# A change to a kernel

A Trainium2 kernel in raw Bass. Each change is traced through the code before it is run; then its result is given, and at the end why.

## The inputs

From the reference program:

~~~python
kernel_name = 'mk_seq_preln_d4_jaxref_r8_6b16f7'
~~~

The reference program's inputs, by name, type and shape:

~~~text
L0_attn_x: float32 [8, 512, 128]
L0_attn_Wq: float32 [128, 128]
L0_attn_Wk: float32 [128, 64]
L0_attn_Wv: float32 [128, 64]
L0_attn_memory: float32 [64, 64]
L0_attn_memory_norm: float32 [64]
L0_attn_memory_weight: float32 [1]
L0_ffn_gate_v: float32 [8, 128]
L0_ffn_gate_g: float32 [8]
L0_ffn_gate_b: float32 [8]
L0_ffn_w1_v: float32 [8, 512, 128]
L0_ffn_w1_g: float32 [8, 512]
L0_ffn_b1: float32 [8, 512]
L0_ffn_w2_v: float32 [8, 128, 512]
L0_ffn_w2_g: float32 [8, 128]
L0_ffn_b2: float32 [8, 128]
L1_attn_qK: float32 [128, 128]
L1_attn_qV: float32 [128, 128]
L1_attn_kK: float32 [128, 128]
L1_attn_kV: float32 [128, 128]
L1_attn_vK: float32 [128, 128]
L1_attn_vV: float32 [128, 128]
L1_attn_pK: float32 [128, 128]
L1_attn_pV: float32 [128, 128]
L1_attn_fK: float32 [512, 128]
L1_attn_fV: float32 [512, 128]
L1_ffn_Wg: float32 [128, 6]
L1_ffn_bg: float32 [6]
L1_ffn_W1: float32 [6, 128, 256]
L1_ffn_b1: float32 [6, 256]
L1_ffn_W2: float32 [6, 256, 128]
L1_ffn_b2: float32 [6, 128]
L2_attn_fw_in_w: float32 [512, 128]
L2_attn_fw_conv_w: float32 [256, 1, 4]
L2_attn_fw_conv_b: float32 [256]
L2_attn_fw_xproj_w: float32 [40, 256]
L2_attn_fw_dt_w: float32 [256, 8]
L2_attn_fw_dt_b: float32 [256]
L2_attn_fw_Alog: float32 [256, 16]
L2_attn_fw_Dp: float32 [256]
L2_attn_fw_out_w: float32 [128, 256]
L2_attn_bw_in_w: float32 [512, 128]
L2_attn_bw_conv_w: float32 [256, 1, 4]
L2_attn_bw_conv_b: float32 [256]
L2_attn_bw_xproj_w: float32 [40, 256]
L2_attn_bw_dt_w: float32 [256, 8]
L2_attn_bw_dt_b: float32 [256]
L2_attn_bw_Alog: float32 [256, 16]
L2_attn_bw_Dp: float32 [256]
L2_attn_bw_out_w: float32 [128, 256]
L2_attn_proj_w: float32 [128, 256]
L2_attn_proj_b: float32 [128]
L2_attn_ln_w: float32 [128]
L2_attn_ln_b: float32 [128]
L2_ffn_gate_W: float32 [128, 8]
L2_ffn_W1: float32 [8, 128, 64]
L2_ffn_b1: float32 [8, 64]
L2_ffn_W2: float32 [8, 64, 128]
L2_ffn_b2: float32 [8, 128]
L2_ffn_Ws1: float32 [128, 64]
L2_ffn_bs1: float32 [64]
L2_ffn_Ws2: float32 [64, 128]
L2_ffn_bs2: float32 [128]
L2_ffn_route_scale: float32 []
L3_attn_Wq: float32 [128, 128]
L3_attn_Wk: float32 [128, 128]
L3_attn_Wv: float32 [128, 128]
L3_ffn_gate_w: float32 [16, 128]
L3_ffn_expert_bias: float32 [16]
L3_ffn_w_gate: float32 [16, 128, 128]
L3_ffn_w_up: float32 [16, 128, 128]
L3_ffn_w_down: float32 [16, 128, 128]
L3_ffn_shared_gate_w: float32 [128, 128]
L3_ffn_shared_up_w: float32 [128, 128]
L3_ffn_shared_down_w: float32 [128, 128]
~~~

## The kernel

This version passes the check below. Parts that the changes do not touch are left out, as marked.

~~~python
from contextlib import ExitStack
import concourse.bass as bass
from concourse import mybir
F32 = mybir.dt.float32
BF16 = mybir.dt.bfloat16
ALU = mybir.AluOpType
ACT = mybir.ActivationFunctionType
AX = mybir.AxisListType
P = 128
NB = 8
L = 512
T = NB * L
NT = T // P
TC = L // P
D = 128
# ... lines 16 to 20 left out
def chunk(c):
    return bass.ds(c * L, L)
# ... lines 23 to 31 left out
def stage_setup(nc, S, inp, fs):
    pending, clears = S.pending, S.clears
    S.pending, S.clears, S.n_cleared = [], [], len(clears)
    with nc.Block() as block:
# ... lines 36 to 44 left out
        def _(dve):
# ... lines 46 to 51 left out
            for sem, count in S.setup_primes + [p for f in fs.values() for p in f.primes]:
# ... lines 53 to 73 left out
def layer_norm(nc, S, src, dst, aside=None, affine=None):
# ... lines 75 to 77 left out
    S.pending, S.clears, S.primes = [], [], []
# ... lines 79 to 81 left out
    shifted = S.sem(f"ln_shifted{call}") if affine is not None else None
    with ExitStack() as ctx:
        def sb(name, shape, dt=F32):
            return ctx.enter_context(nc.sbuf_tensor(f"ln_{name}{call}", shape, dt))
        sq = [sb(f"sq{k}", [P, L]) for k in range(2)]
        parts, rows = sb("parts", [P, 96], BF16), sb("rows", [96, P], BF16)
        rest, std, v, rstd = (sb(n, [P, NT]) for n in ("rest", "std", "v", "rstd"))
        ring = ctx.enter_context(nc.psum_tensor(f"ln_ring{call}", [P, 4, L], F32))
        var = ctx.enter_context(nc.psum_tensor(f"ln_var{call}", [P, NT], F32))
        turned = ctx.enter_context(nc.psum_tensor(f"ln_turned{call}", [96, P], F32))
# ... lines 92 to 100 left out
        def _(pe):
            def means(c):
                pe.wait_ge(S.ln_centered, base + c + 1)
                nc.tensor.matmul(ring[:, c % 4, :], S.mean_w[:, :], src[:, chunk(c)],
# ... lines 105 to 121 left out
            nc.tensor.matmul(turned[:, :], parts[:, :], S.ident_b[:, :], start=True, stop=True).then_inc(S.ln_turned, 1)
# ... lines 123 to 131 left out
        def _(dve):
            for sem, count in primes:
                dve.sem_inc(sem, count)
            for c in range(NB):
                dve.wait_ge(S.ln_mean, base + c + 1)
                nc.vector.tensor_tensor(dst[:, chunk(c)], src[:, chunk(c)], ring[:, c % 4, :],
                                        ALU.subtract).then_inc(S.ln_centered, 1)
                if aside is not None:
# ... lines 140 to 142 left out
            nc.vector.tensor_scalar(v[:, :], var[:, :], EPS, None, ALU.add)
# ... lines 144 to 146 left out
            chain(nc.vector.tensor_scalar(v[:, :], v[:, :], -0.5, 1.5, ALU.mult, ALU.add))
            chain(nc.vector.tensor_tensor(rstd[:, :], rstd[:, :], v[:, :], ALU.mult))
            chain(nc.vector.tensor_copy(parts[:, 0:NT], rstd[:, :]))
            chain(nc.vector.tensor_tensor(rest[:, :], rstd[:, :], parts[:, 0:NT], ALU.subtract))
            nc.vector.tensor_copy(parts[:, SELW:SELW + NT], rest[:, :]).then_inc(S.ln_split, 1)
            dve.wait_ge(S.ln_split, call + 1)
            nc.vector.tensor_tensor(parts[:, 2 * SELW:2 * SELW + NT], rest[:, :], parts[:, SELW:SELW + NT],
                                    ALU.subtract).then_inc(S.ln_rstd, 1)
            dve.wait_ge(S.ln_turned, call + 1)
            nc.vector.tensor_copy(rows[:, :], turned[:, :]).then_inc(S.ln_rows, 1)
            def add_shifted(c):
                dve.wait_ge(shifted, c + 1)
                nc.vector.tensor_tensor(S.x[:, chunk(c)], S.x[:, chunk(c)], dst[:, chunk(c)], ALU.add)
            for c in range(NB):
                dve.wait_ge(S.ln_spread, base + c + 1)
                nc.vector.tensor_tensor(dst[:, chunk(c)], dst[:, chunk(c)], ring[:, c % 4, :],
                                        ALU.mult).then_inc(S.ln_normed, 1)
                if affine is not None and c >= 2:
                    add_shifted(c - 2)
            if affine is not None:
                add_shifted(NB - 2)
                add_shifted(NB - 1)
            if aside is not None:
                aside.vector(dve, NB)
        @block.scalar
        def _(act):
            for c in range(NB):
                act.wait_ge(S.ln_centered, base + c + 5)
                act.wait_ge(S.ln_var, base + c + 1)
                nc.scalar.activation(sq[c % 2][:, :], dst[:, chunk(c)], ACT.Square).then_inc(S.ln_squared, 1)
            act.wait_ge(S.ln_var, base + NB + 2)
            nc.scalar.activation(std[:, :], var[:, :], ACT.Sqrt, bias=S.eps[:, 0:1]).then_inc(S.ln_std, 1)
            if aside is not None:
                aside.scalar(act)
            if affine is not None:
                gain, offset = affine
                for c in range(NB):
                    act.wait_ge(S.ln_normed, base + c + 5)
                    nc.scalar.activation(dst[:, chunk(c)], dst[:, chunk(c)], ACT.Identity, bias=offset, scale=gain
                                         ).then_inc(shifted, 1)
        @block.gpsimd
        def _(pool):
# ... lines 189 to 192 left out
            if aside is not None:
                aside.gpsimd(pool)
def layer_norm_twice(nc, S, src, once, twice):
# ... lines 196 to 198 left out
    S.pending, S.primes = [], []
    clears, S.clears = S.clears, []
# ... lines 201 to 204 left out
    with ExitStack() as ctx:
        def sb(name, shape, dt=F32):
            return ctx.enter_context(nc.sbuf_tensor(f"ln2_{name}{call}", shape, dt))
# ... lines 208 to 210 left out
        rest = sb("rest", [P, 2, NT])
        std, v, rstd = sb("std", [P, 2, NT]), sb("v", [P, 2, NT]), sb("rstd", [P, 2, NT])
        ring = ctx.enter_context(nc.psum_tensor(f"ln2_ring{call}", [P, 4, L], F32))
        var = ctx.enter_context(nc.psum_tensor(f"ln2_var{call}", [P, NT], F32))
        turned = ctx.enter_context(nc.psum_tensor(f"ln2_turned{call}", [96, 2, P], F32))
# ... lines 216 to 224 left out
        def _(pe):
            def means(c):
                pe.wait_ge(S.ln_centered, base + c + 1)
                nc.tensor.matmul(ring[:, c % 4, :], S.mean_w[:, :], src[:, chunk(c)],
# ... lines 229 to 245 left out
            for j in range(2):
                last = nc.tensor.matmul(turned[:, j, :], parts[:, j, :], S.ident_b[:, :], start=True, stop=True)
# ... lines 248 to 259 left out
        def _(dve):
# ... lines 261 to 263 left out
            for c in range(NB):
                dve.wait_ge(S.ln_mean, base + c + 1)
                nc.vector.tensor_tensor(once[:, chunk(c)], src[:, chunk(c)], ring[:, c % 4, :],
# ... lines 267 to 269 left out
            nc.vector.tensor_scalar(v[:, 0, :], var[:, :], EPS, None, ALU.add)
            nc.vector.tensor_scalar(v[:, 1, :], var[:, :], 1.0 + EPS, EPS * EPS, ALU.mult, ALU.add)
# ... lines 272 to 274 left out
            chain(nc.vector.tensor_scalar(v[:, :, :], v[:, :, :], -0.5, 1.5, ALU.mult, ALU.add))
            chain(nc.vector.tensor_tensor(rstd[:, :, :], rstd[:, :, :], v[:, :, :], ALU.mult))
            chain(nc.vector.tensor_copy(parts[:, :, 0:NT], rstd[:, :, :]))
            chain(nc.vector.tensor_tensor(rest[:, :, :], rstd[:, :, :], parts[:, :, 0:NT], ALU.subtract))
            nc.vector.tensor_copy(parts[:, :, SELW:SELW + NT], rest[:, :, :]).then_inc(S.ln_split, 1)
            dve.wait_ge(S.ln_split, call + 1)
            nc.vector.tensor_tensor(parts[:, :, 2 * SELW:2 * SELW + NT], rest[:, :, :], parts[:, :, SELW:SELW + NT],
                                    ALU.subtract).then_inc(S.ln_rstd, 1)
            dve.wait_ge(S.ln_turned, call + 1)
            nc.vector.tensor_copy(rows[:, :, :], turned[:, :, :]).then_inc(S.ln_rows, 1)
            for c in range(NB):
                dve.wait_ge(S.ln_spread, base + c + 1)
                nc.vector.tensor_tensor(twice[:, chunk(c)], once[:, chunk(c)], ring[:, 2 * (c % 2) + 1, :], ALU.mult)
                nc.vector.tensor_tensor(once[:, chunk(c)], once[:, chunk(c)], ring[:, 2 * (c % 2), :],
                                        ALU.mult).then_inc(S.ln_normed, 1)
        @block.scalar
        def _(act):
            for c in range(NB):
                act.wait_ge(S.ln_centered, base + c + 5)
                act.wait_ge(S.ln_var, base + c + 1)
                nc.scalar.activation(sq[c % 2][:, :], once[:, chunk(c)], ACT.Square).then_inc(S.ln_squared, 1)
# ... lines 296 to 304 left out
def mixture(nc, S, f):
    E, EG, K, kind = f.E, f.EG, f.K, f.kind
    U, R, LAG = len(f.units), 4, 2
    gated = f.units[0].up is not None
# ... lines 309 to 316 left out
    HN, QN = NT // 2, NT // 4
    RANKS = E + 13
    PER = -(-RANKS // U)
    TURN_AT = LAG + 1
# ... lines 321 to 323 left out
    S.pending, S.clears, S.primes = [], [], []
# ... lines 325 to 328 left out
    with ExitStack() as ctx:
        def sb(name, shape, dt=F32):
            return ctx.enter_context(nc.sbuf_tensor(f"{f.name}_{name}", shape, dt))
        def ps(name, shape):
            return ctx.enter_context(nc.psum_tensor(f"{f.name}_{name}", shape, F32))
        gates_b = sb("gates_b", [96, T], BF16)
        gates_f = sb("gates_f", [96, T]) if f.b2 is not None else None
        sq = [sb(f"sq{k}", [P, L]) for k in range(2)]
        root_parts, root_rows = sb("root_parts", [P, 96], BF16), sb("root_rows", [96, P], BF16)
        root_rest = sb("root_rest", [P, NT])
        std, v, rstd = sb("std", [P, NT]), sb("v", [P, NT]), sb("rstd", [P, NT])
        lg, score, key = sb("lg", [P, NT, E]), sb("score", [P, NT, E]), sb("key", [P, NT, E])
        beats = sb("beats", [P, NT, E, E], BF16)
        rank, picked = sb("rank", [P, NT, E]), sb("picked", [P, NT, E])
        top, total = sb("top", [P, NT]), sb("total", [P, NT])
        gate, rest = sb("gate", [P, NT, EG]), sb("rest", [P, NT, EG])
        parts = sb("parts", [P, NT, 96], BF16)
        a, s = sb("a", [P, R, L]), sb("s", [P, R, L])
        m = sb("m", [P, R, L]) if gated else None
        hid = ps("hid", [P, 4, L])
        spread = ps("spread", [P, 2, L])
        y = ps("y", [P, L])
        turned = ps("turned", [96, TC, P])
        ring = hid
        var, root_turned = spread[:, 0, 0:NT], spread[0:96, 0, P:2 * P]
# ... lines 354 to 373 left out
        def _(pe):
            def means(c):
                pe.wait_ge(S.ln_centered, base + c + 1)
                nc.tensor.matmul(ring[:, c % 4, :], S.mean_w[:, :], S.x[:, chunk(c)],
# ... lines 378 to 394 left out
            def turn(c):
# ... lines 396 to 398 left out
                for t in range(TC):
                    last = nc.tensor.matmul(turned[:, t, :], parts[:, c * TC + t, :], S.ident_b[:, :],
# ... lines 401 to 430 left out
            for n in range(NB * U + LAG):
                if n < NB * U:
# ... lines 433 to 438 left out
                    if gated:
                        nc.tensor.matmul(hid[:, 2 * (n % 2), :], unit.w1, h[:, chunk(c)], start=True, stop=True)
                        nc.tensor.matmul(hid[:, 2 * (n % 2) + 1, :], unit.up, h[:, chunk(c)], start=True, stop=True
                                         ).then_inc(f.hidden, 1)
                    else:
                        nc.tensor.matmul(hid[:, n % 4, :], unit.w1, h[:, chunk(c)], start=True, stop=True
                                         ).then_inc(f.hidden, 1)
                if n >= LAG:
                    c, u = divmod(n - LAG, U)
# ... lines 448 to 451 left out
                    pe.wait_ge(f.scaled, n - LAG + 1)
                    nc.tensor.matmul(y[:, :], f.units[u].w2, s[:, (n - LAG) % R, :], start=(u == 0),
                                     stop=(u == U - 1 and f.b2 is None)).then_inc(f.used, 1)
                    if u == U - 1 and f.b2 is not None:
                        pe.wait_ge(f.turned_copied_f, c + 1)
                        nc.tensor.matmul(y[:, :], f.b2, gates_f[:, chunk(c)], start=False,
                                         stop=True).then_inc(f.summed, 1)
                if n < NB * U:
                    c, u = divmod(n, U)
                    g = group_of[u]
                    if groups[g][0] == u:
# ... lines 463 to 470 left out
                        nc.tensor.matmul(spread[:, k % 2, :], f.units[u].gate, gates_b[:, chunk(c)],
# ... lines 472 to 475 left out
        def _(act):
# ... lines 477 to 483 left out
            def copy_gates(c):
                act.wait_ge(f.turned_done, c + 1)
                nc.scalar.activation(gates_b[:, chunk(c)], turned[:, :, :].rearrange("p t n -> p (t n)"),
                                     ACT.Copy).then_inc(f.turned_copied, 1)
            for c in range(NB):
                act.wait_ge(S.ln_centered, base + c + 5)
                act.wait_ge(S.ln_var, base + c + 1)
                nc.scalar.activation(sq[c % 2][:, :], h[:, chunk(c)], ACT.Square).then_inc(S.ln_squared, 1)
# ... lines 492 to 496 left out
            for n in range(NB * U):
# ... lines 498 to 503 left out
                nc.scalar.activation(a[:, n % R, :], hid[:, slot, :], f.func,
                                     bias=unit.bias if unit.bias is not None else 0.0,
                                     scale=unit.scale if unit.scale is not None else 1.0).then_inc(f.activated, 1)
# ... lines 507 to 509 left out
        def _(pool):
# ... lines 511 to 516 left out
            if f.b2 is not None:
                for c in range(NB):
                    pool.wait_ge(f.turned_copied, c + 1)
                    nc.gpsimd.tensor_copy(gates_f[:, chunk(c)], gates_b[:, chunk(c)]).then_inc(f.turned_copied_f, 1)
        @block.vector
        def _(dve):
            step = Chain(dve, f.step, f.prep_steps)
            def normalise(c):
                dve.wait_ge(f.logits_done, c + 1)
                dve.wait_ge(S.ln_spread, base + c + 1)
                nc.vector.tensor_tensor(h[:, chunk(c)], h[:, chunk(c)], ring[:, c % 4, :],
                                        ALU.mult).then_inc(S.ln_normed, 1)
            def take_logits(n):
# ... lines 530 to 532 left out
                if kind in ("mask", "softmax"):
                    dve.wait_ge(f.logits_read, n + 1)
                    step(nc.vector.tensor_tensor(key[:, half(n), :], lg[:, half(n), :], rows(f.router_bias, HN), ALU.add))
# ... lines 536 to 539 left out
            def rank_step(n, k):
                t = quarter(n)
                if k == 0:
# ... lines 543 to 545 left out
                    elif kind == "sigmoid_bias":
                        dve.wait_ge(f.score_done, n // 2 + 1)
                        step(nc.vector.tensor_tensor(key[:, t, :], score[:, t, :], rows(f.router_bias, QN), ALU.add))
# ... lines 549 to 557 left out
                elif k == E + 1:
                    step(nc.vector.tensor_reduce(rank[:, t, :], beats[:, t, :, :], AX.X, ALU.add))
# ... lines 560 to 562 left out
                elif k <= E + 8:
# ... lines 564 to 570 left out
                    elif k == E + 5:
                        step(nc.vector.tensor_reduce(total[:, t], picked[:, t, :], AX.X, ALU.add))
# ... lines 573 to 587 left out
            def scale(n):
# ... lines 589 to 599 left out
                if u == 0 and c >= 1:
                    add(c - 1)
            def add(c):
                if f.b2 is not None:
                    dve.wait_ge(f.summed, c + 1)
                else:
                    dve.wait_ge(f.used, U * c + U)
                nc.vector.tensor_tensor(S.x[:, chunk(c)], S.x[:, chunk(c)], y[:, :], ALU.add).then_inc(f.added, 1)
            for sem, count in primes:
                dve.sem_inc(sem, count)
            for c in range(NB):
                dve.wait_ge(S.ln_mean, base + c + 1)
                nc.vector.tensor_tensor(h[:, chunk(c)], S.x[:, chunk(c)], ring[:, c % 4, :],
# ... lines 613 to 615 left out
            nc.vector.tensor_scalar(v[:, :], var, EPS, None, ALU.add)
# ... lines 617 to 619 left out
            chain(nc.vector.tensor_scalar(v[:, :], v[:, :], -0.5, 1.5, ALU.mult, ALU.add))
            chain(nc.vector.tensor_tensor(rstd[:, :], rstd[:, :], v[:, :], ALU.mult))
            chain(nc.vector.tensor_copy(root_parts[:, 0:NT], rstd[:, :]))
            chain(nc.vector.tensor_tensor(root_rest[:, :], rstd[:, :], root_parts[:, 0:NT], ALU.subtract))
            nc.vector.tensor_copy(root_parts[:, SELW:SELW + NT], root_rest[:, :]).then_inc(S.ln_split, 1)
            dve.wait_ge(S.ln_split, call + 1)
            nc.vector.tensor_tensor(root_parts[:, 2 * SELW:2 * SELW + NT], root_rest[:, :],
                                    root_parts[:, SELW:SELW + NT], ALU.subtract).then_inc(S.ln_rstd, 1)
# ... lines 628 to 652 left out
            add(NB - 1)
# ... lines 654 to 696 left out
    S.at = s
    S.setup_primes += [(s.maxed, 3), (s.exp_done, 2), (s.pv_done, 2), (s.evacuated, 2)]
def attend(nc, S, a):
# ... lines 700 to 702 left out
    with ExitStack() as ctx:
        def sb(name, shape, dt=F32):
            return ctx.enter_context(nc.sbuf_tensor(f"{a.name}_{name}", shape, dt))
        def ps(name, shape):
            return ctx.enter_context(nc.psum_tensor(f"{a.name}_{name}", shape, F32))
# ... lines 708 to 720 left out
        st = ps("st", [P, 2, 2 * L])
        sc = ps("sc", [P, 3, L])
        pv = ps("pv", [P, L])
# ... lines 724 to 749 left out
        def _(sp):
            def load(b, g, k, first=False):
# ... lines 752 to 759 left out
                for i in range(3):
                    r = 3 * DH * i
                    sp.dma_start(q[k][r:r + 3 * DH, 4 * g:4 * g + 4, :],
                                 a.q_rows[4 * g:4 * g + 4, :, chunk(b)].rearrange("h r n -> r h n")
                                 ).then_inc(s.stack[k][g], 16)
                    for j in range(3):
                        sp.dma_start(kk[k][r + DH * j:r + DH * j + DH, n * g:n * g + n, :],
                                     a.k_rows[n * g:n * g + n, DH * i:DH * i + DH, chunk(b)].rearrange("h r n -> r h n")
# ... lines 768 to 773 left out
            def load_v(b, k, first=False):
# ... lines 775 to 777 left out
                sp.dma_start(v_in[k][:, :, :], a.v[chunk(b), :].rearrange("(t p) c -> p t c", p=P)
# ... lines 779 to 864 left out
        def _(pe):
# ... lines 866 to 927 left out
            def body(b, A, B, k):
                for w, bb, wb, odd in waves(b, A, B):
                    kb = k ^ odd
                    for j in range(4):
                        if bb is not None:
# ... lines 933 to 943 left out
                        if j % 2 == 1:
# ... lines 945 to 947 left out
                            elif bb is not None:
# ... lines 949 to 951 left out
        def _(act):
# ... lines 953 to 964 left out
            def body(b, A, B, k):
                for w, bb, wb, odd in waves(b, A, B):
                    if bb is not None:
# ... lines 968 to 1007 left out
def store_parts(sp, dst, c, parts, sem):
    for i in range(3):
        sp.dma_start(dst[:, DH * i:DH * i + DH, chunk(c)], parts[:, i, :]).then_inc(sem, 16)
# ... lines 1011 to 1015 left out
    s.projected = sem("pj_projected")
    s.copied = sem("pj_copied")
# ... lines 1018 to 1020 left out
    S.pj = s
    S.setup_primes += [(s.copied, 3), (s.q_parts, 2), (s.k_parts, 2), (s.stored[0], STORES), (s.stored[1], STORES)]
def layer0_attention(nc, S, inp, f):
    a = new_attention(nc, S, "a0", 8, False)
    KV = a.KVH * DH
    with ExitStack() as ctx:
        def sb(name, shape, dt=F32):
            return ctx.enter_context(nc.sbuf_tensor(f"p0_{name}", shape, dt))
# ... lines 1029 to 1043 left out
def layer0_project(nc, S, a, w, f):
# ... lines 1045 to 1048 left out
    sigma, summed, inverted, widened, spread_inv, retrieved, num_copied, merged = (
        sem(f"m0_{n}") for n in ("sigma", "den", "inverted", "widened", "spread", "num", "num_copied", "merged"))
    step, k_step = sem("m0_step"), sem("m0_k_step")
    squared, counted, rooted, gained, listed, copied_out = (
        sem(f"m0_wn_{n}") for n in ("squared", "summed", "rooted", "gained", "diagonal", "spread"))
# ... lines 1054 to 1059 left out
    with ExitStack() as ctx:
        def sb(name, shape, dt=F32):
            return ctx.enter_context(nc.sbuf_tensor(f"p0_{name}", shape, dt))
        def ps(name, shape):
            return ctx.enter_context(nc.psum_tensor(f"p0_{name}", shape, F32))
# ... lines 1065 to 1074 left out
        qk_ps, v_ps = ps("qk_ps", [P, 2, L]), ps("v_ps", [P, TC, P])
        q_ps, k_ps = qk_ps[:, 0, :], qk_ps[:, 1, :]
        num, spread, den = ps("num", [P, L]), ps("spread", [P, L]), ps("den", [P, TC, 2])
        sums = ps("sums", [P, 48])
# ... lines 1079 to 1081 left out
        def _(sp):
            for c in range(NB):
                k = c % 2
                sp.wait_ge(s.copied, 3 * c + 6)
                sp.dma_start(a.v[chunk(c), :].rearrange("(t p) n -> p t n", p=P), vf[k][:, :, :]
# ... lines 1087 to 1094 left out
        def _(pe):
            def project(c):
                pe.wait_ge(s.copied, 3 * c + 1)
                nc.tensor.matmul(q_ps, w.q[:, :], S.h[:, chunk(c)], start=True, stop=True).then_inc(s.projected, 1)
                pe.wait_ge(s.copied, 3 * c + 2)
                nc.tensor.matmul(k_ps, w.kv[:, :], S.h[:, chunk(c)], start=True, stop=True).then_inc(s.projected, 1)
# ... lines 1101 to 1105 left out
            def denominators(c):
# ... lines 1107 to 1112 left out
                last.then_inc(summed, 1)
# ... lines 1114 to 1154 left out
        def _(act):
            act.wait_ge(w.loaded, w.count)
            nc.scalar.activation(S.w_mem[:, :], S.w_mem[:, :], ACT.Sigmoid).then_inc(opened, 1)
            def copy_num(c):
                act.wait_ge(retrieved, c + 1)
                if c >= 1:
                    act.wait_ge(merged, c)
# ... lines 1162 to 1214 left out
        def _(dve):
# ... lines 1216 to 1223 left out
            def elu(c):
                k = c % 2
                dve.wait_ge(expd, c + 1)
                if c >= 1:
                    dve.wait_ge(summed, c)
                    dve.wait_ge(retrieved, c)
                chain(nc.vector.tensor_scalar(sg[:, :], e[k][:, :], 1.0, None, ALU.add))
# ... lines 1231 to 1233 left out
                nc.vector.scalar_tensor_tensor(out=sg[:, :], in0=sg[:, :], scalar=-2.0, in1=high[k][:, :],
                                               op0=ALU.mult, op1=ALU.add).then_inc(sigma, 1)
            def invert(c):
                dve.wait_ge(summed, c + 1)
# ... lines 1238 to 1240 left out
            def merge(c):
                dve.wait_ge(spread_inv, c + 1)
                dve.wait_ge(num_copied, c + 1)
                chain(nc.vector.tensor_tensor(inv[:, :], num_f[:, :], spread[:, :], ALU.mult))
                nc.vector.scalar_tensor_tensor(out=S.x[:, chunk(c)], in0=inv[:, :], scalar=S.w_mem[:, 0:1],
                                               in1=S.x[:, chunk(c)], op0=ALU.mult, op1=ALU.add).then_inc(merged, 1)
# ... lines 1247 to 1262 left out
            nc.vector.tensor_scalar(S.w_dot[:, :], S.w_mem[:, :], -1.0, 1.0, ALU.mult, ALU.add)
            for c in range(NB):
# ... lines 1265 to 1268 left out
                if c >= 1:
                    merge(c - 1)
# ... lines 1271 to 1273 left out
            merge(NB - 1)
            scale_w2(1)
def combine(nc, S, a, dst, weight=None):
# ... lines 1277 to 1280 left out
    with ExitStack() as ctx:
# ... lines 1282 to 1285 left out
        rows = a.pv.rearrange("b g (j r) n -> (b g j) r n", j=4)
        block = ctx.enter_context(nc.Block())
        @block.sync
        def _(sp):
            sp.dma_start(den[:, :], rows[:, DH, :]).then_inc(den_loaded, 16)
            for b in range(NB):
                if b >= 4:
                    sp.wait_ge(multiplied, b - 3)
                sp.dma_start(num[:, b % 4, :], rows[H * b:H * b + H, 0:DH, :]).then_inc(num_loaded[b % 4], 16)
        @block.gpsimd
        def _(pool):
            nc.gpsimd.memset(pick[:, :, :], 0.0).then_inc(picked, 1)
            pool.wait_ge(picked, 1)
            view = pick[:, :, :].rearrange("k b (h d) -> k (b h) d", d=DH)
            nc.gpsimd.affine_select(out=view, in_=view, compare_op=ALU.not_equal, fill=1.0, base=0,
                                    pattern=[[-1, P], [0, DH]], channel_multiplier=1).then_inc(picked, 1)
        @block.tensor
        def _(pe):
            pe.wait_ge(picked, 2)
            pe.wait_ge(inverse, 1)
            for b in range(NB):
                if b >= 4:
                    pe.wait_ge(multiplied, b - 3)
                nc.tensor.matmul(inv[:, b % 4, :], pick[:, b, :], den[:, :], start=True, stop=True).then_inc(spread, 1)
        @block.vector
        def _(dve):
            dve.wait_ge(den_loaded, 16)
            nc.vector.reciprocal(den[:, :], den[:, :]).then_inc(inverse, 1)
            for b in range(NB):
                dve.wait_ge(num_loaded[b % 4], 16 * (b // 4 + 1))
                dve.wait_ge(spread, b + 1)
                to = dst[:, b * L:(b + 1) * L]
                if weight is None:
                    nc.vector.tensor_tensor(to, num[:, b % 4, :], inv[:, b % 4, :], ALU.mult).then_inc(multiplied, 1)
                else:
                    nc.vector.tensor_tensor(num[:, b % 4, :], num[:, b % 4, :], inv[:, b % 4, :], ALU.mult
                                            ).then_inc(inverse, 1)
                    dve.wait_ge(inverse, b + 2)
                    nc.vector.scalar_tensor_tensor(out=to, in0=num[:, b % 4, :], scalar=weight, in1=to,
                                                   op0=ALU.mult, op1=ALU.add).then_inc(multiplied, 1)
def pattention_semaphores(S):
    s, sem = State(), S.sem
    s.calls = s.step_base = 0
    s.h_copied = sem("pt_h")
    s.scored = sem("pt_scored")
    s.negated = sem("pt_negated")
    s.expd = sem("pt_expd")
    s.normed = sem("pt_normed")
    s.turned = sem("pt_turned")
    s.taken = sem("pt_taken")
    s.summed = sem("pt_summed")
    s.merged = sem("pt_merged")
    s.step = sem("pt_step")
    S.pt = s
    S.setup_primes += [(s.expd, 2), (s.turned, 4), (s.taken, 2), (s.summed, 2), (s.merged, 1)]
def pattention(nc, S, name, src, keys, values, groups, a=None, merge=None):
    s, pj = S.pt, S.pj
    call = s.calls
    s.calls += 1
    nt = sum(groups)
    ng = len(groups)
    first = [sum(groups[:g]) for g in range(ng)]
    scale = float(D) ** -0.5
    c0, t0 = NB * call, NT * call
    if a is not None:
        pc, s0 = NB * pj.calls, 4 * STORES * pj.calls
        pj.calls += 1
    with ExitStack() as ctx:
        def sb(n, shape, dt=F32):
            return ctx.enter_context(nc.sbuf_tensor(f"{name}_{n}", shape, dt))
        def ps(n, shape):
            return ctx.enter_context(nc.psum_tensor(f"{name}_{n}", shape, F32))
        hc = [sb(f"h{k}", [P, L]) for k in range(2)]
        prob = sb("prob", [P, 4, nt, P])
        turned = [sb(f"turned{k}", [P, nt, L]) for k in range(2)]
        top, neg, total, inv = (sb(n, [P, 4, ng]) for n in ("top", "neg", "total", "inv"))
        sc, tp = ps("sc", [P, 2, L]), ps("tp", [P, 2, L])
        if a is not None:
            qf, kf, vf = ([sb(f"{n}f{k}", [P, L]) for k in range(2)] for n in "qkv")
            qp, kp = ([sb(f"{n}p{k}", [P, 3, L], BF16) for k in range(2)] for n in "qk")
# ... lines 1366 to 1372 stand in the diff
        if a is not None:
            @block.sync
            def _(sp):
                with sp.Fori(0, NB // 2) as i:
                    for k in range(2):
                        c = 2 * i + k
                        sp.wait_ge(pj.copied, 3 * (pc + c) + 6)
                        alone(sp, S)
                        sp.dma_start(a.v[chunk(c), :].rearrange("(t p) n -> p t n", p=P),
                                     vf[k][:, :].rearrange("p (t n) -> p t n", t=TC)).then_inc(pj.stored[k], 16)
                        sp.wait_ge(pj.q_parts, pc + c + 3)
                        alone(sp, S)
                        store_parts(sp, a.q_rows, c, qp[k], pj.stored[k])
                        sp.wait_ge(pj.k_parts, pc + c + 3)
                        alone(sp, S)
                        store_parts(sp, a.k_rows, c, kp[k], pj.stored[k])
                for k in range(2):
                    sp.wait_ge(pj.stored[k], s0 + STORES * (NB // 2 + 1))
        @block.gpsimd
        def _(pool):
            def copy_h(c):
                if c >= 2:
                    pool.wait_ge(s.scored, t0 + 4 * (c - 2) + 4)
                alone(pool, S)
                nc.gpsimd.tensor_copy(hc[c % 2][:, :], src[:, chunk(c)]).then_inc(s.h_copied, 1)
            def split_k(c):
                k = c % 2
                pool.wait_ge(pj.copied, 3 * (pc + c) + 5)
                pool.wait_ge(pj.stored[k], s0 + STORES * (c // 2) + STORES)
                alone(pool, S)
                chain = Chain(pool, pj.k_step, 3 * c)
                split3(chain, nc.gpsimd, kf[k][:, :], k_rest[:, :], kp[k],
                       lambda: alone(pool, S)).then_inc(pj.k_parts, 1)
            copy_h(0)
            copy_h(1)
            for c in range(NB):
                if c + 2 < NB:
                    copy_h(c + 2)
                if a is not None:
                    split_k(c)
        @block.tensor
        def _(pe):
            def project(c, n):
                k = c % 2
                pe.wait_ge(pj.copied, 3 * (pc + c) + n + 1)
                if n < 2:
                    nc.tensor.matmul(outs[n][:, :], values[n], turned[k][:, n, :], start=True, stop=True
                                     ).then_inc(pj.projected, 1)
                    return
                for t in range(TC):
                    last = nc.tensor.matmul(outs[2][:, t * P:(t + 1) * P], turned[k][:, 2, t * P:(t + 1) * P], values[2],
# ... lines 1424 to 1429 stand in the diff
                if u < NT:
                    k, t = u // 4 % 2, u % 4
                    if t == 0:
                        pe.wait_ge(s.h_copied, c0 + u // 4 + 1)
                    pe.wait_ge(s.expd, t0 + u + 1)
                    nc.tensor.matmul(sc[:, u % 2, 0:nt * P], hc[k][:, t * P:(t + 1) * P], keys, start=True,
                                     stop=True).then_inc(s.scored, 1)
                if u >= 2:
                    v = u - 2
                    pe.wait_ge(s.normed, t0 + v + 1)
                    pe.wait_ge(s.taken, t0 + v + 1)
                    for n in range(nt):
# ... lines 1442 to 1460 stand in the diff
        def _(act):
            def take(c, n):
                k = c % 2
                act.wait_ge(pj.projected, 3 * (pc + c) + n + 1)
                if n == 0:
                    act.wait_ge(pj.q_parts, pc + c + 1)
                elif n == 1:
                    act.wait_ge(pj.k_parts, pc + c + 1)
                else:
                    act.wait_ge(pj.stored[k], s0 + STORES * (c // 2) + STORES)
                nc.scalar.activation((qf, kf, vf)[n][k][:, :], outs[n][:, :], ACT.Copy).then_inc(pj.copied, 1)
            for u in range(NT + 2):
                if u < NT:
                    act.wait_ge(s.negated, t0 + u + 1)
                    act.wait_ge(s.turned, t0 + u + 1)
                    for g in range(ng):
                        last = nc.scalar.activation(
                            prob[:, u % 4, first[g]:first[g] + groups[g], :],
                            sc[:, u % 2, first[g] * P:(first[g] + groups[g]) * P].rearrange("p (n m) -> p n m", m=P),
                            ACT.Exp, bias=neg[:, u % 4, g:g + 1], scale=scale,
                            accum_out=total[:, u % 4, g:g + 1])
                    last.then_inc(s.expd, 1)
                if u >= 2:
                    v = u - 2
                    c = v // 4
                    k = c % 2
                    act.wait_ge(s.turned, t0 + v + 5)
                    if v % 4 == 0:
                        act.wait_ge(s.summed, c0 + c + 1)
                    nc.scalar.activation(turned[k][:, :, (v % 4) * P:(v % 4 + 1) * P],
                                         tp[:, v % 2, 0:nt * P].rearrange("p (n m) -> p n m", m=P),
                                         ACT.Copy).then_inc(s.taken, 1)
                if a is not None and u >= 6 and (u - 6) % 4 < 3:
                    take((u - 6) // 4, (u - 6) % 4)
            if a is not None:
                for n in range(3):
                    take(NB - 1, n)
        @block.vector
        def _(dve):
            def negate(u):
                dve.wait_ge(s.scored, t0 + u + 1)
                chain = Chain(dve, s.step, s.step_base + max(2 * u - 1, 0))
                chain(nc.vector.tensor_reduce(top[:, u % 4, :],
                                              sc[:, u % 2, 0:nt * P].rearrange("p (g m) -> p g m", g=ng), AX.X, ALU.max))
                nc.vector.tensor_scalar(neg[:, u % 4, :], top[:, u % 4, :], -scale, None, ALU.mult
                                        ).then_inc(s.negated, 1)
            def norm(u):
                dve.wait_ge(s.expd, t0 + u + 3)
                chain = Chain(dve, s.step, s.step_base + 2 * u + (2 if u < NT - 1 else 1))
                chain(nc.vector.reciprocal(inv[:, u % 4, :], total[:, u % 4, :]))
                for g in range(ng):
                    p = prob[:, u % 4, first[g]:first[g] + groups[g], :]
                    last = nc.vector.tensor_scalar(p, p, inv[:, u % 4, g:g + 1], None, ALU.mult)
# ... lines 1514 to 1520 stand in the diff
                    dve.wait_ge(pj.copied, 3 * (pc + c) + 4)
                    dve.wait_ge(pj.stored[k], s0 + STORES * (c // 2) + STORES)
                    nc.vector.tensor_copy(qp[k][:, 0, :], qf[k][:, :]).then_inc(pj.q_step, 1)
                    return
                dve.wait_ge(pj.q_step, pj.q_steps + 3 * c + step)
                if step == 1:
                    nc.vector.tensor_tensor(q_rest[:, :], qf[k][:, :], qp[k][:, 0, :], ALU.subtract).then_inc(pj.q_step, 1)
                elif step == 2:
                    nc.vector.tensor_copy(qp[k][:, 1, :], q_rest[:, :]).then_inc(pj.q_step, 1)
# ... lines 1530 to 1546 stand in the diff
        s.step_base += 2 * NT
def layer1_attention(nc, S, inp):
    a = new_attention(nc, S, "a1", 16, True)
    s = S.pt
    with ExitStack() as ctx:
        def sb(n, shape, dt=F32):
            return ctx.enter_context(nc.sbuf_tensor(f"a1_{n}", shape, dt))
        g = sb("g", [D, T])
        keys, fkeys, pkeys = sb("keys", [D, 3 * P]), sb("fkeys", [D, 4 * P]), sb("pkeys", [D, P])
        values, fvalues, pvalues = sb("values", [P, 3, D]), sb("fvalues", [P, 4, D]), sb("pvalues", [P, D])
        s.loaded = S.sem("a1_loaded")
        loads = [(keys[:, 0:P], inp["a1_qKT"]), (keys[:, P:2 * P], inp["a1_kKT"]), (keys[:, 2 * P:], inp["a1_vKT"]),
                 (values[:, 0, :], inp["L1_attn_qV"]), (values[:, 1, :], inp["L1_attn_kV"]),
                 (values[:, 2, :], inp["L1_attn_vV"]), (pkeys[:, :], inp["a1_pKT"]), (pvalues[:, :], inp["L1_attn_pV"]),
                 (fkeys[:, :], inp["a1_fKT"]), (fvalues[:, :, :], inp["L1_attn_fV"].rearrange("(n p) c -> p n c", p=P))]
        S.pending = [(dst, src, s.loaded) for dst, src in loads] + S.pending
        s.loaded_count = 16 * len(loads)
        layer_norm_twice(nc, S, S.x, S.h, g)
        pattention(nc, S, "a1q", g, keys[:, :], [values[:, n, :] for n in range(3)], [1, 1, 1], a=a)
# ... lines 1566 to 1577 stand in the diff
        pattention(nc, S, "a1f", S.h, fkeys[:, :], [fvalues[:, n, :] for n in range(4)], [4], merge=merge_outer)
LOG1P = ((1.0091787943684127, 1.1116931889027009), (-0.08503787137606685, 3.273833261641785),
         (-1.43055840539456, 2.7158022586526567), (-2.329466773006516, 0.4346164918572432))
LOG1P_SCALE = 0.0051261021233726485
def layer2_mamba(nc, S, inp):
    sem = S.sem
    INNER, STATES, RANK, TAPS = 2 * D, 16, D // 16, 4
    H2 = INNER // P
    UNITS = 2 * NB
    LAG = 3
    BY_POOL = (2, 4, 6, 11, 13, 15)
    COPY_AT = {3: 2, 5: 4, 11: 11, 14: 13, 15: 15}
    with ExitStack() as ctx:
        def sb(n, shape, dt=F32):
            return ctx.enter_context(nc.sbuf_tensor(f"a2_{n}", shape, dt))
        proj, small = sb("proj", [P, H2, D]), sb("small", [P, 3])
        loaded, prepared, limited = (sem(f"a2_{n}") for n in ("loaded", "prepared", "limited"))
        cols = {}
        width = 0
        for name, n in (("in", 2 * INNER), ("xproj", H2 * (96 + RANK)), ("out", H2 * D), ("dt_b", H2),
                        ("conv_b", H2), ("Dp", H2), ("Alog", H2 * STATES)):
            cols[name] = (width, width + n)
            width += n
        pack = [sb(f"pack{d}", [P, width]) for d in range(2)]
        def w(d, name):
            lo, hi = cols[name]
            return pack[d][:, lo:hi]
        taps = [sb(f"taps{d}", [P, TAPS, INNER]) for d in range(2)]
        dt_w = [sb(f"dt_w{d}", [96 + RANK, INNER]) for d in range(2)]
        diag = [sb(f"diag{d}", [P, H2, P]) for d in range(2)]
        neg_a = [sb(f"neg_a{d}", [P, H2 * STATES]) for d in range(2)]
        shifts = sb("shifts", [P, len(LOG1P)])
        for d, (pk, cv, dw) in enumerate(((inp["a2_fw_packT"], inp["a2_fw_convT"], inp["a2_fw_dtT"]),
                                          (inp["a2_bw_packT"], inp["a2_bw_convT"], inp["a2_bw_dtT"]))):
            S.pending += [(pack[d][:, :], pk, loaded),
                          (taps[d][:, :, :].rearrange("p j c -> p (j c)"), across(cv, TAPS * INNER), loaded),
                          (dt_w[d][96:, :], dw, loaded)]
        S.pending += [(proj[:, :, :].rearrange("p k c -> p (k c)"), inp["a2_projT"], loaded),
                      (small[:, :], inp["a2_smallT"], loaded)]
        class Prepare:
            def vector(self, dve, c):
                if c == 0:
                    for q, (shift, _) in enumerate(LOG1P):
                        nc.vector.memset(shifts[:, q:q + 1], shift)
                if c == 6:
                    dve.wait_ge(loaded, 8 * 16)
                    for d in range(2):
                        nc.vector.tensor_scalar(w(d, "Alog"), w(d, "Alog"), 88.0, None, ALU.min).then_inc(limited, 1)
                    for d in range(2):
                        for k in range(H2):
                            nc.vector.tensor_scalar(diag[d][:, k, :], S.ident[:, :], w(d, "Dp")[:, k:k + 1], None,
                                                    ALU.mult)
                if c == NB:
                    dve.wait_ge(prepared, 2)
                    for d in range(2):
                        nc.vector.tensor_scalar(neg_a[d][:, :], neg_a[d][:, :], -1.0, None, ALU.mult)
            def scalar(self, act):
                act.wait_ge(limited, 2)
                for d in range(2):
                    nc.scalar.activation(neg_a[d][:, :], w(d, "Alog"), ACT.Exp).then_inc(prepared, 1)
            def gpsimd(self, pool):
                pool.wait_ge(loaded, 8 * 16)
                for d in range(2):
                    nc.gpsimd.tensor_tensor(
                        taps[d][:, :, :], taps[d][:, :, :],
                        w(d, "in")[:, 0:INNER].rearrange("p (o c) -> p o c", o=1).to_broadcast([P, TAPS, INNER]),
                        ALU.mult)
        layer_norm(nc, S, S.x, S.h, Prepare())
        with ExitStack() as inner:
            def si(n, shape, dt=F32):
                return inner.enter_context(nc.sbuf_tensor(f"a2_{n}", shape, dt))
            capped_a = [si(f"capped_a{d}", [P, H2, STATES]) for d in range(2)]
            peak = si("peak", [P, H2, 1])
            u, sz, delta = (si(n, [P, 2, H2, L]) for n in ("u", "sz", "delta"))
            soft_t, soft_r = (si(n, [P, H2, L]) for n in ("soft_t", "soft_r"))
            xp = si("xp", [96 + RANK, L])
            spread = si("spread", [P, 4, 4, L])
            decay = si("decay", [P, 4, H2, L])
            g = si("g", [P, 8, H2, L])
            du_s, pd = si("du_s", [P, H2, L]), si("pd", [P, 2, H2, L])
# ... lines 1658 to 1732 left out
            def pe_unit(b, d, first, last_unit, ahead=True, projects=True):
                U = 2 * b + d
                nb, nd = (b, 1) if d == 0 else (b + 1, 0)
                for n in range(STATES):
# ... lines 1737 to 1744 left out
                    if n >= LAG:
                        pe_gate_sum(U, d, n - LAG)
                    elif not first:
                        pe_gate_sum(U - 1, 1 - d, STATES - LAG + n)
# ... lines 1749 to 1838 left out
            def dve_factor(d, V, q):
# ... lines 1840 to 1844 left out
                nc.vector.scalar_tensor_tensor(bank[:, :, :] if q == len(LOG1P) - 1 else delta[:, d, :, :],
                                               bank[:, :, :], LOG1P[q][1],
                                               soft_t[:, :, :] if q == 0 else delta[:, d, :, :], ALU.add, ALU.mult
                                               ).then_inc(multiplied, 1)
            def dve_delta(d, V):
                chain = Chain(nc.vector, dve_step, STEPS_DVE * V)
                nc.vector.wait_ge(multiplied, len(LOG1P) * (V + 1))
                chain(nc.vector.scalar_tensor_tensor(delta[:, d, :, :], bank[:, :, :], LOG1P_SCALE, soft_r[:, :, :],
                                                     ALU.mult, ALU.add))
# ... lines 1854 to 1871 left out
            def dve_scan(U, d, n):
# ... lines 1873 to 1876 left out
                for k in range(H2):
                    nc.vector.wait_ge(drive_done, H2 * s + k + 1)
                    nc.vector.tensor_tensor_scan(g[:, n % 8, k, way], decay[:, n % 4, k, way],
                                                 drive[:, k, way], 0.0, ALU.mult, ALU.add).then_inc(scanned, 1)
# ... lines 1881 to 1884 left out
            def dve_o(b, d, U):
                nc.vector.wait_ge(o_summed, U + 1)
                wait(nc.vector, p_summed, b)
                nc.vector.tensor_tensor(o[:, d, :], bank[:, 0, :], h_of(b), ALU.add).then_inc(o_done, 1)
# ... lines 1889 to 1957 left out
            def _(pe):
# ... lines 1959 to 1972 left out
                for n in range(STATES - LAG, STATES):
# ... lines 1974 to 2017 left out
        layer_norm(nc, S, S.h, S.h, affine=(small[:, 1:2], small[:, 2:3]))
MASKED_PROB = 1e-9
def layer3_attention(nc, S, inp):
# ... lines 2021 to 2025 left out
    with ExitStack() as ctx:
        def sb(n, shape, dt=F32):
            return ctx.enter_context(nc.sbuf_tensor(f"a3_{n}", shape, dt))
# ... lines 2029 to 2032 left out
        constant, later, used, summed, added = (
            sem(f"a3_{n}") for n in ("constant", "later", "used", "summed", "added"))
# ... lines 2035 to 2057 left out
        def _(pe):
# ... lines 2059 to 2083 left out
            def products(n):
# ... lines 2085 to 2098 left out
                if n == N - 1:
                    pe.wait_ge(used, N)
                    pe.sem_inc(summed, 1)
            def masked_products(i):
# ... lines 2103 to 2107 left out
                last.then_inc(summed, 1)
# ... lines 2109 to 2172 left out
        def _(dve):
# ... lines 2174 to 2183 left out
            def invert(n):
# ... lines 2185 to 2187 left out
                chain(nc.vector.tensor_reduce(total[:, n % 2, :], e[:, n % 4, :, :].rearrange("p b w -> p w b"),
                                              AX.X, ALU.add))
                nc.vector.reciprocal(total[:, n % 2, :], total[:, n % 2, :]).then_inc(inverted, 1)
            def add(i):
                dve.wait_ge(summed, i + 1)
                x = S.x[:, :].rearrange("p (b s) -> p b s", s=L)[:, :, i * P:(i + 1) * P]
                nc.vector.tensor_tensor(x, x, out(i), ALU.add).then_inc(added, 1)
            nc.vector.memset(const[:, :], MASKED_PROB).then_inc(constant, 1)
            centre(0)
            for n in range(N):
# ... lines 2198 to 2200 left out
                if n == N - 2:
                    add(0)
            for i in range(1, TC):
                add(i)
        @block.gpsimd
        def _(pool):
            def sum_later():
                pool.wait_ge(copied, len(groups))
                nc.gpsimd.tensor_tensor(rest_v[1][:, :, :], v[:, 2, :, :], v[:, 3, :, :], ALU.add).then_inc(later, 1)
                pool.wait_ge(later, 1)
                nc.gpsimd.tensor_tensor(rest_v[0][:, :, :], v[:, 1, :, :], rest_v[1][:, :, :],
                                        ALU.add).then_inc(later, 1)
# ... lines 2213 to 2231 left out
def new_mixture(S, name, kind, E, EG, K, func, units, factor=1.0, prep_steps=0):
# ... lines 2233 to 2252 left out
    f.summed = sem(f"{name}_summed")
# ... lines 2254 to 2263 left out
def load_b2(S, f, b2, src, E, shared=None):
    for part in range(3):
        load(S, f, b2[SELW * part:SELW * part + E, :], src)
        if shared is not None:
# ... lines 2268 to 2340 left out
def build(nc, inp, out, stages):
    S = State()
    with ExitStack() as ctx:
        def sb(name, shape, dt=F32):
            return ctx.enter_context(nc.sbuf_tensor(name, shape, dt))
# ... lines 2346 to 2350 left out
        S.sem = sem
        S.pending, S.clears, S.primes, S.setup_primes = [], [], [], []
        S.ln_calls = 0
        S.x = sb("x", [D, T])
        S.h = sb("h", [D, T])
        S.ones, S.mean_w, S.eps = sb("ones", [P, P]), sb("mean_w", [P, P]), sb("eps", [P, 1])
        S.ident, S.ident_b = sb("ident", [P, P]), sb("ident_b", [P, P], BF16)
        S.sel, S.sel_pair = sb("sel", [96, SELW, P], BF16), sb("sel_pair", [96, 4, P], BF16)
        S.x_loaded, S.setup_step, S.cleared = sem("x_loaded"), sem("setup_step"), sem("cleared")
        S.stored, S.passed = sem("stored"), sem("passed")
        S.ln_mean, S.ln_centered, S.ln_squared, S.ln_var = (sem(f"ln_{n}") for n in ("mean", "centered", "squared", "var"))
        S.ln_std, S.ln_rstd, S.ln_rows, S.ln_spread = (sem(f"ln_{n}") for n in ("std", "rstd", "rows", "spread"))
        S.ln_normed, S.ln_step, S.ln_turned, S.ln_split = (sem(f"ln_{n}") for n in ("normed", "step", "turned", "split"))
        n_lasting = len(handles)
        first = ExitStack()
        def sb_first(name, shape, dt=F32):
            return first.enter_context(nc.sbuf_tensor(name, shape, dt))
# ... lines 2368 to 2371 left out
        S.w_mem, S.w_dot = sb("w_mem", [P, 1]), sb("w_dot", [P, 1])
# ... lines 2373 to 2382 left out
        def sb_middle(name, shape, dt=F32):
            return middle.enter_context(nc.sbuf_tensor(name, shape, dt))
# ... lines 2385 to 2396 left out
        last = ExitStack()
        def sb_last(name, shape, dt=F32):
            return last.enter_context(nc.sbuf_tensor(name, shape, dt))
# ... lines 2400 to 2475 left out
~~~

## The check

Each version is built for the chip and then run in the instruction-level simulator with its race detector on. The run must end, and the outputs must be finite and agree with the reference within bounds. A version can fail by a data race, a semaphore race, a deadlock, NaN or inf, wrong values, a read of memory that it has not written, or a refusal by the build. The simulator fills memory that was never written with NaN and refuses most reads of bytes that still belong to an earlier tile.

## Change 1, to the kernel above

~~~diff
--- before.py
+++ after.py
@@ -1366,7 +1366,7 @@
             q_rest, k_rest = sb("q_rest", [P, L]), sb("k_rest", [P, L])
             outs = [ps(f"{n}_ps", [P, L]) for n in "qkv"]
         else:
-            y = ps("y", [P, L])
+            y = ps("y", [P, 2, L])
         block = ctx.enter_context(nc.Block())
         def tile(i, u):
             return t0 + 8 * i + u
@@ -1424,6 +1424,15 @@
                                             start=True, stop=True)
                 last.then_inc(pj.projected, 1)
                 pe.sem_inc(s.summed, 1)
+            def add_values(c, n):
+                if n == 0:
+                    pe.wait_ge(s.taken, t0 + 4 * c + 6)
+                    if c >= 2:
+                        pe.wait_ge(s.merged, s.merged_base + c)
+                last = nc.tensor.matmul(y[:, c % 2, :], values[n], turned[c % 2][:, n, :], start=(n == 0),
+                                        stop=(n == nt - 1))
+                if n == nt - 1:
+                    last.then_inc(s.summed, 1)
             if s.loaded_count:
                 pe.wait_ge(s.loaded, s.loaded_count)
             for u in range(NT + 2):
@@ -1442,19 +1451,14 @@
                         last = nc.tensor.transpose(tp[:, v % 2, n * P:(n + 1) * P], prob[:, v % 4, n, :],
                                                    S.ident[:, :])
                     last.then_inc(s.turned, 1)
-                    if v % 4 == 3:
-                        c = v // 4
-                        k = c % 2
-                        pe.wait_ge(s.taken, t0 + v + 3)
-                        if a is None:
-                            pe.wait_ge(s.merged, s.merged_base + c + 1)
-                            for n in range(nt):
-                                last = nc.tensor.matmul(y[:, :], values[n], turned[k][:, n, :], start=(n == 0),
-                                                        stop=(n == nt - 1))
-                            last.then_inc(s.summed, 1)
+                if a is None and u >= 6 and (u - 6) % 4 < nt:
+                    add_values((u - 6) // 4, (u - 6) % 4)
                 if a is not None and u >= 5 and (u - 5) % 4 < 3:
                     project((u - 5) // 4, (u - 5) % 4)
-            if a is not None:
+            if a is None:
+                for n in range(nt):
+                    add_values(NB - 1, n)
+            else:
                 project(NB - 1, 1)
                 project(NB - 1, 2)
         @block.scalar
@@ -1514,7 +1518,7 @@
                 last.then_inc(s.normed, 1)
             def finish(c):
                 dve.wait_ge(s.summed, c0 + c + 3)
-                merge(dve, c, y)
+                merge(dve, c, y[:, c % 2, :])
             def split_q(c, step):
                 k = c % 2
                 if step == 0:
@@ -1530,17 +1534,19 @@
                 else:
                     nc.vector.tensor_tensor(qp[k][:, 2, :], q_rest[:, :], qp[k][:, 1, :], ALU.subtract
                                             ).then_inc(pj.q_parts, 1)
+            LAG = 5 + nt
             negate(0)
             for u in range(NT):
                 if u < NT - 1:
                     negate(u + 1)
                 norm(u)
-                if a is None and u % 4 == 2 and u > 4:
-                    finish(u // 4 - 1)
+                if a is None and u >= LAG and (u - LAG) % 4 == 0:
+                    finish((u - LAG) // 4)
                 if a is not None and u >= 7:
                     split_q((u - 7) // 4, (u - 7) % 4)
             if a is None:
-                finish(NB - 1)
+                for c in range((NT - 1 - LAG) // 4 + 1, NB):
+                    finish(c)
             else:
                 for step in range(NT - 7, 4 * NB):
                     split_q(step // 4, step % 4)
@@ -1566,12 +1572,12 @@
         attend(nc, S, a)
         combine(nc, S, a, g)
         def merge_inner(dve, c, y):
-            nc.vector.tensor_tensor(g[:, chunk(c)], S.h[:, chunk(c)], y[:, :], ALU.add).then_inc(s.merged, 1)
+            nc.vector.tensor_tensor(g[:, chunk(c)], S.h[:, chunk(c)], y, ALU.add).then_inc(s.merged, 1)
         s.merged_base = 0
         pattention(nc, S, "a1p", g, pkeys[:, :], [pvalues[:, :]], [1], merge=merge_inner)
         layer_norm(nc, S, g, S.h)
         def merge_outer(dve, c, y):
-            nc.vector.tensor_tensor(g[:, chunk(c)], g[:, chunk(c)], y[:, :], ALU.add).then_inc(s.merged, 1)
+            nc.vector.tensor_tensor(g[:, chunk(c)], g[:, chunk(c)], y, ALU.add).then_inc(s.merged, 1)
             dve.wait_ge(s.merged, s.merged_base + c + 2)
             nc.vector.tensor_tensor(S.x[:, chunk(c)], S.x[:, chunk(c)], g[:, chunk(c)], ALU.add)
         s.merged_base = NB
~~~

### Trace

1. The diff, hunk by hunk.
 - `y` in the `a is None` branch grows from `[P, L]` to `[P, 2, L]`, from one PSUM bank to two.
 - A new `add_values(c, n)` on the PE waits on `s.taken` and `s.merged`, writes `y[:, c % 2, :]`, reads `turned[c % 2][:, n, :]`, and increments `s.summed` at n = nt-1.
 - The block `if v % 4 == 3:` goes, with its `s.taken` wait, its `s.merged` wait and its matmuls. Calls to `add_values` in the loop and a tail replace it. The `project` calls stay.
 - `finish` passes `y[:, c % 2, :]` to `merge`.
 - The DVE loop calls `finish` with LAG = 5 + nt, and the tail finishes the remaining chunks.
 - `merge_inner` and `merge_outer` take `y` as an access pattern already sliced.

2. Space. With `a is None`, `sc` takes 2 banks, `tp` 2 and `y` 2, so 6 of 8. With `a`, the three `outs` make 7, unchanged. Each `y` half is 512 fp32 = 2 KiB, one bank. The tensor operand `y` in the merges is a DVE read with one PSUM input, which is legal.

3. Can `add_values` overwrite a `y` half still being read? `s.merged` is primed with 1, so after finish(j) it is base + j + 2. The wait `s.merged_base + c` for c = 2 needs base + 2, which is finish(0). For c = 7 it needs base + 7, which is finish(5). Each is the previous user of half c % 2. For c = 0 and 1 in the second call, the base is 8 and the earlier call has ended its block. The rotation holds.

4. Does the accumulation survive being spread over iterations? For nt = 4 and c = 0 the four matmuls fall at u = 6, 7, 8, 9, with score matmuls and transposes between them. The Trainium skill (PSUM) says a first matmul clears the written bits of its own bank and quadrants only. `sc` and `tp` lie in other banks, and the next `y` group opens at u = 10 in the other half. The sum is intact.

5. Is `turned[k]` complete for `add_values`, and kept until its last read? `s.taken` is primed with 2, so t0 + 4c + 6 means tile 4c+3 has been taken. ACT refills the buffer for chunk c+2 after `s.summed` reaches c0 + c + 3. With its prime of 2, that is the sum of chunk c, incremented at n = nt-1. Both ends are covered for the `a is None` calls.

6. Do the `finish` counts and the waits deadlock? For nt = 1, LAG = 6: u = 6, 10, ..., 30 gives chunks 0 to 6, and the tail range starts at 25 // 4 + 1 = 7. For nt = 4, LAG = 9: u = 9, ..., 29 gives 0 to 5, and the tail starts at 22 // 4 + 1 = 6, giving 6 and 7. Every chunk is finished once. finish(c) at DVE trip 5 + nt + 4c follows negate(u+1), whose score comes from PE trip u+1, after the last value matmul of chunk c. For c = 7 the PE tail needs taken = t0 + 34, tile 31, which ACT takes at trip 33 after the transposes of PE trip 33. It also needs finish(5), which is in the DVE loop. No cycle.

7. Does merging later harm `g` as source? `merge_inner` writes chunk c of `g` after `s.summed`, which follows the scores of that chunk. Those follow its `copy_h`. Closed.

8. The removed block once more, listing its waits. `pe.wait_ge(s.merged, ...)` sat under `if a is None`. But `pe.wait_ge(s.taken, t0 + v + 3)` sat directly under `if v % 4 == 3:`, so it also ran when `a` is given. After the change it exists only inside `add_values`, which is called only when `a is None`. The call `pattention(nc, S, "a1q", ..., a=a)` thus loses it. What used it there?

9. `project(c, n)` reads `turned[k][:, n, :]`, all 512 columns. Its first call for chunk c is at u = 5 + 4c, so v = 4c+3, directly after where the removed wait stood. For c = 0: u = 5, v = 3, and the old wait needed `taken` >= t0 + 6, which is prime 2 plus tiles 0 to 3. The reader was ordered behind ACT's write of columns 384 to 511.

10. Does another wait cover that write at u = 5?
 - `pe.wait_ge(s.expd, t0 + u + 1)` needs 6: prime 2 plus exp of tiles 0 to 3, ACT trip 3.
 - `pe.wait_ge(s.normed, t0 + v + 1)` needs 4: the norm of tile 3 on the DVE.
 - `pe.wait_ge(s.taken, t0 + v + 1)` needs 4: prime 2 plus tiles 0 and 1.
 - `project`'s `pe.wait_ge(pj.copied, 3 * (pc + c) + n + 1)` is satisfied for c = 0, n = 0 by the prime of 3 and earlier calls' copies.
 None requires tile 3, or even tile 2, to have been taken.

11. Timing makes it worse. ACT's copy of tile 3 waits `act.wait_ge(s.turned, t0 + v + 5)` = t0 + 8: prime 4 plus the transposes of tile 3. Those transposes are the instructions the PE issued just before `project(0, 0)`. PE matmuls then follow without a stop, while ACT can only begin its write to `turned[0][:, :, 384:512]`. The read of `values[0]` times `turned[0][:, 0, :]` and that write have no order between them. Columns 384 to 511 are also unwritten at that moment for chunk 0.

12. A middle trip, c = 3: u = 17, v = 15. The waits give taken tile 13 and, through `pj.copied`, take(2, 0), which ACT issues at trip 14. ACT takes tile 15 at trip 17. Uncovered again. For n = 1 at u = 18 the transpose wait reaches tile 14 only, so tile 15 is still uncovered. The last chunk is alike at u = 33.

13. Weighing. The double-buffered `y` path closes everywhere: its riskiest access, the reuse of a half, is held by the `s.merged` wait. The query/key/value call lost its only order between ACT's last write into `turned[k]` and the PE's read. This occurs on every schedule, from the first chunk. Stale values would follow later, but the unordered pair itself is met at the access, so the forecast is a data race on SBUF.

Verdict before the run: it fails with a data race (chance of passing: 3 in 100).

### Result

The version failed with a data race.

~~~text
RaceCondition: Single-core race (core 0)
READ(a1q_turned0) without proper synchronization with prior op WRITE(a1q_turned0) which is Activation instruction #697, but this READ is only synchronized with Activation instructions through #693.
Prior Instruction I-11470 : ACT Activation wait:S[pt_turned]>=7 out=[dt.float32@a1q_turned0_set+256:[[1536, 128], [512, 3], [1, 128]]] in=[dt.float32@a1q_tp_set:[[1024, 128], [1, 384]], 0, 1, 0] func=ActivationFunctionType.Copy  update:S[pt_taken]++1
Current Instruction I-11160 :  PE Matmult wait:S[pj_copied]>=25 out=[dt.float32@a1q_q_ps_set:[[512, 128], [1, 512]]] in=[dt.float32@a1q_turned0_set:[[1536, 128], [1, 512]], dt.float32@a1_values_set:[[384, 128], [1, 128]]] start_tensor_calc=True stop_tensor_calc=True tile_size=(128, 128) tile_position=(0, 0)  update:S[pj_projected]++1
~~~

## Trying a fix

Step 10 found it: the Matmult with `pj_copied>=25` is `project(0, 0)`, ordered only through tile 1's copy, #693; the writer, #697 (`pt_turned>=7`, offset 256), copies tile 2. Before `project`'s first matmul of each chunk, a repair must restore the dropped wait on `s.taken`.

~~~diff
--- before.py
+++ after.py
@@ -1415,4 +1415,6 @@
             def project(c, n):
                 k = c % 2
+                if n == 0:
+                    pe.wait_ge(s.taken, t0 + 4 * c + 6)
                 pe.wait_ge(pj.copied, 3 * (pc + c) + n + 1)
                 if n < 2:
~~~

`project(c, 0)` runs at v = 4c+3, so the wait stands where the removed one stood, with the same count: prime 2 plus tiles 0 to 4c+3. The PE has already issued those transposes, so no cycle arises, and tile 4c+4 cannot be taken before the wait. The remaining risk is the spread `add_values` path, which the first fault hid; there `s.taken`, `s.merged` and `s.summed` each cover their accesses by recount, and uncounted increments follow counted ones on one engine. Chance of passing: 93 in 100.

The patched version passed the check.

The run confirms that ordering the PE behind tile 4c+3's copy removes the race; the patched version was not run on a chip. The patch cures the fault: the wait precedes the chunk's first matmul, and its `n == 1` and `n == 2` calls, the tail's included, follow on the same engine. It gives up no part of the change, only the freedom to start `project` before that copy. No other printed reader needs mending.

## Why change 1 failed

The rule comes from the Trainium skill's architecture page: engines run in parallel and synchronise only through semaphores. Before the change, `pe.wait_ge(s.taken, t0 + v + 3)` held the PE until ACT had filled all four column blocks of `turned[k]`, whether or not `a` was given. A chip is open to the same harm, since no wait left before `project(c, 0)` orders the PE behind ACT's copies of tiles 4c+2 and 4c+3; the wrong numbers themselves were not observed.

The trace in hindsight. Step 8 decided it, by seeing that the removed `s.taken` wait was not under `if a is None`. Steps 9 and 10 carried it to the read and counted each surviving wait, and their counts hold. Step 11 follows tile 3, while the message names tile 2, which step 10 had included with "or even tile 2". The middle trip in step 12 also recounts.

The patched version keeps the double-buffered `y` and the late `finish`, so its pass supports steps 2 to 7 in the simulator. No second fault showed.

To carry over. When a block with shared waits is moved into a helper for one branch, check the nesting of each removed wait and list every reader in the other branch that relied on it. Then count which producer step each surviving wait still covers.
